# A change to a kernel

A Trainium2 kernel in raw Bass. Each change is traced through the code before it is run; then its result is given, and at the end why.

## The inputs

From the reference program:

~~~python
kernel_name = 'mk_xattn_ffn_d4_seqx_r8_2a48ef'
~~~

The reference program's inputs, by name, type and shape:

~~~text
x: float32 [4, 512, 128]
ctx_1024: float32 [4, 77, 128]
mask_Bx1xSxS2_bk1: bool [4, 1, 512, 77]
mask_BxS2_ik0: int32 [4, 77]
mask_1x1xSxS2_bk0: bool [1, 1, 512, 77]
L0_xattn_Wq: float32 [128, 128]
L0_xattn_bq: float32 [128]
L0_xattn_Wk: float32 [128, 128]
L0_xattn_bk: float32 [128]
L0_xattn_Wv: float32 [128, 128]
L0_xattn_bv: float32 [128]
L0_xattn_Wo: float32 [128, 128]
L0_xattn_bo: float32 [128]
L0_ffn_ln_gamma: float32 [128]
L0_ffn_ln_beta: float32 [128]
L0_ffn_gate_w: float32 [8, 128]
L0_ffn_w1: float32 [8, 256, 128]
L0_ffn_w2: float32 [8, 128, 256]
L1_xattn_q_w: float32 [128, 128]
L1_xattn_q_b: float32 [128]
L1_xattn_k_w: float32 [128, 128]
L1_xattn_k_b: float32 [128]
L1_xattn_v_w: float32 [128, 128]
L1_xattn_v_b: float32 [128]
L1_ffn_Wg: float32 [8, 128, 512]
L1_ffn_Wu: float32 [8, 128, 512]
L1_ffn_Wd: float32 [8, 512, 128]
L2_xattn_Wq: float32 [128, 128]
L2_xattn_Wk: float32 [128, 128]
L2_xattn_Wv: float32 [128, 128]
L2_xattn_Wo: float32 [128, 128]
L2_ffn_w1_shared: float32 [128, 512]
L2_ffn_w2_shared: float32 [512, 128]
L2_ffn_w1_routed: float32 [8, 128, 512]
L2_ffn_w2_routed: float32 [8, 512, 128]
L2_ffn_w_router: float32 [128, 8]
L3_xattn_gamma_media: float32 [128]
L3_xattn_beta_media: float32 [128]
L3_xattn_gamma_lat: float32 [128]
L3_xattn_beta_lat: float32 [128]
L3_xattn_Wq: float32 [128, 1024]
L3_xattn_bq: float32 [1024]
L3_xattn_Wkv: float32 [128, 2048]
L3_xattn_bkv: float32 [2048]
L3_xattn_Wo: float32 [1024, 128]
L3_xattn_bo: float32 [128]
L3_ffn_gate_w: float32 [128, 8]
L3_ffn_w1: float32 [8, 128, 512]
L3_ffn_w3: float32 [8, 128, 512]
L3_ffn_w2: float32 [8, 512, 128]
~~~

## The kernel

This version passes the check below. Parts that the changes do not touch are left out, as marked.

~~~python
import concourse.bass as bass
from concourse import mybir
from contextlib import ExitStack
PHASES = 8
B, S, D = 4, 512, 128
KC = 77
P = 128
NT = B * S // P
TB = 4
NB = NT // TB
EPS = 1e-5
NE = 8
H, HD = 16, 8
HG = 4
NG = H // HG
GW = HG * KC
NCH = 3
CH = -(-GW // NCH)
GWP = NCH * CH
VC = HD + 1
NEG = -1e30
LH, LD = 8, 128
KEYS = S + KC
KP = KC + 1
KW = S + KP
# ... lines 26 to 32 stand in the diff
          f0, f1, f2, f3, xw, xcols, out):
    f32, f32r, bf16 = mybir.dt.float32, mybir.dt.float32r, mybir.dt.bfloat16
    i32, u8 = mybir.dt.int32, mybir.dt.uint8
    ALU = mybir.AluOpType
    ACT = mybir.ActivationFunctionType
    AX = mybir.AxisListType
    ds = bass.ds
    stack = ExitStack()
    with stack:
        def sb(name, shape, dt=f32):
            return stack.enter_context(nc.sbuf_tensor(name, shape, dt))
        def sem(name):
            return stack.enter_context(nc.semaphore(name))
        psum = stack.enter_context(nc.psum_tensor("psum", [P, 8 * 512], f32))
        def bank(n, width=512):
            return psum[:, n * 512:n * 512 + width]
        x = sb("x", [P, NT, D])
        xh = sb("xh", [P, NB * KW], f32r)
        xl = sb("xl", [P, NB * KW], f32r)
# ... lines 52 to 58 stand in the diff
        nhv = sb("nhv", [P, NT])
        seed = sb("seed", [P, NT], i32)
        rstd = sb("rstd", [P, NT])
        rtmp = sb("rtmp", [P, NT])
        rstd2 = sb("rstd2", [P, NT])
        ctxT = sb("ctxT", [P, B * KC])
        aw = sb("aw", [P, 11 * P])
        wqh = sb("wqh", [P, 3 * P], f32r)
# ... lines 67 to 89 stand in the diff
        m1f = shared[:, 1024:1024 + B * KC].rearrange("p (b k) -> p b k", k=KC)
        m2u = shared[:, 1536:1536 + TB * KC // 4].bitcast(u8).rearrange("p (t k) -> p t k", k=KC)
        shifted = [shared[:, s * NG * GW:(s + 1) * NG * GW].rearrange("p (g k) -> p g k", g=NG)
# ... lines 93 to 109 stand in the diff
        combs = [shared[:, s * NT * P:(s + 1) * NT * P] for s in range(3)]
        gw = sb("gw", [P, 3, NE])
        gwg = sb("gwg", [P, NE])
# ... lines 113 to 130 left out
        xwT = shared[:, 4096:4096 + 3 * 512]
        crow = wraw[0:KC, 2048:2048 + B * D].rearrange("k (b d) -> k b d", b=B)
# ... lines 133 to 140 stand in the diff
        xprob = [shared[:, s * KW:s * KW + KEYS] for s in range(XS)]
        wsum = sb("wsum", [P, NT])
        comb = sb("comb", [P, NT, NE])
        combT = shared[0:NE, 0:NT * P]
        one_rows = sb("one_rows", [NT, P])
        comb_dram = [nc.dram_tensor(f"comb_dram{n}", [NE + 1, NT * P], f32, kind="Internal").ap() for n in range(3)]
        x_loaded, ctx_loaded, small_loaded = sem("x_loaded"), sem("ctx_loaded"), sem("small_loaded")
# ... lines 148 to 151 left out
        xn_ready, xT_ps, xh_done, xl_done = sem("xn_ready"), sem("xT_ps"), sem("xh_done"), sem("xl_done")
        x_done = sem("x_done")
        k_ps, k_free, kh_done, kl_done = sem("k_ps"), sem("k_free"), sem("kh_done"), sem("kl_done")
# ... lines 155 to 161 stand in the diff
        o_used, ont_ready, ot_done, out_ready, x_upd = (
            sem("o_used"), sem("ont_ready"), sem("ot_done"), sem("out_ready"), sem("x_upd"))
# ... lines 164 to 178 left out
        stats_done = sem("stats_done")
# ... lines 180 to 183 left out
            def link(self, ins):
                self.n += 1
                ins.then_inc(self.sem, 1)
                self.eng.wait_ge(self.sem, self.base + self.n)
            def enter(self, i, each):
                self.outer, self.each = self.base + self.n, each
                self.base, self.n = i * each + self.outer, 0
            def leave(self, times):
                assert self.n == self.each, (self.n, self.each)
                self.base, self.n = self.outer + times * self.each, 0
# ... lines 194 to 250 left out
        split_before = {item: sum(it[0] != "y" for it in in_order[:j]) for j, item in enumerate(in_order)}
        def score_tile(n):
            return 4 * (n // 5) + n % 5 if n < SLOTS and n % 5 < 4 else None
        def key_cols(b, t):
# ... lines 255 to 260 stand in the diff
            return ap.broadcast_to([n if d == at else size for d, size in enumerate(ap.shape)])
        @block.sync
        def _(sp):
            sp.dma_start(ctxT[:], ctx_t).then_inc(ctx_loaded, 16)
# ... lines 265 to 271 stand in the diff
            sp.dma_start(x[:], x_in.rearrange("b (t p) d -> p (b t) d", p=P)).then_inc(x_loaded, 16)
            sp.dma_start(gw[:], gates.rearrange("p (n e) -> p n e", n=3)).then_inc(late_loaded, 16)
            sp.dma_start(xc[:], xcols).then_inc(late_loaded, 16)
            sp.dma_start(crow, ctx_rows.rearrange("b k d -> k b d")).then_inc(late_loaded, 16)
# ... lines 276 to 282 stand in the diff
                if routed:
                    sp.wait_ge(consts, 1)
                    sp.dma_start(comb_dram[f.route][NE, :].rearrange("(a n) -> a n", n=P), one_rows[:]
                                 ).then_inc(comb_stored, 16)
                if f.index > 1:
                    sp.wait_ge(x_done, weights_free(f))
                else:
                    sp.wait_ge(cols_ps, 1)
                with sp.Fori(0, f.iters) as i:
                    for s in range(f.U):
                        sp.wait_ge(f.split, i * f.U + (s + 1))
# ... lines 294 to 298 left out
                    for s in range(f.U if routed else 0):
                        sp.wait_ge(f.y_used, i * f.NS + (s + 1) * NB)
                        sp.dma_start(combs[s],
                                     comb_dram[f.route][ds(i * f.U + s, 1), :].broadcast_to([P, NT * P])).then_inc(f.cb_in[s], 16)
            sp.wait_ge(x_done, len(phases))
            sp.dma_start(out.rearrange("b (t p) d -> p (b t) d", p=P), x[:]).then_inc(out_stored, 16)
            sp.wait_ge(out_stored, 16)
        @block.gpsimd
        def _(pool):
            st = Steps(pool, pool_step)
            g = nc.gpsimd
            g.memset(ident[:], 0.0)
# ... lines 311 to 330 stand in the diff
            st.link(g.affine_select(out=spread, in_=spread, compare_op=ALU.not_equal, fill=1.0, base=0,
                                    pattern=[[0, HG], [-1, KC]], channel_multiplier=1))
            for j in range(NCH):
                g.affine_select(out=cmask[:, j], in_=cmask[:, j], compare_op=ALU.is_ge, fill=0.0,
                                base=KC - 1 - CH * j, pattern=[[0, NG], [KC, HG]], channel_multiplier=-1)
            st.link(g.affine_select(out=tri[:], in_=tri[:], compare_op=ALU.is_ge, fill=0.0, base=-1,
                                    pattern=[[1, NE], [-1, NE]], channel_multiplier=0))
# ... lines 338 to 341 left out
            def clear_yacc(n):
                pool.wait_ge(xT_ps, NB * (n + 1))
                pool.sem_inc(pool_turn, 1)
                g.memset(yacc, 0.0).then_inc(yacc_zero, 1)
# ... lines 346 to 362 stand in the diff
                        pool.wait_ge(x_rec, m + 1)
                        g.tensor_scalar(xprob[m % XS], xprob[m % XS], xrd[:, z], 1.0, ALU.mult, ALU.mult
                                        ).then_inc(x_norm, 1)
                else:
                    for s in range(f.U):
                        pool.sem_inc(f.split, 1)
# ... lines 369 to 384 left out
        def _(act):
# ... lines 386 to 407 left out
            for n, (kind, f) in enumerate(phases):
# ... lines 409 to 418 left out
                if kind == "wide":
# ... lines 420 to 434 left out
                    def softmax(m):
                        u = m // 4
                        act.wait_ge(xs_max, m + 1)
                        if u >= 2:
                            act.wait_ge(xt_ready, 5 * (u - 1))
                        z = slice(m % XS, m % XS + 1)
                        o = 2 * (m % 2) * 512 + 512 - K0
                        a.activation(xprob[m % XS], psum[:, o:o + KEYS], ACT.Exp,
                                     bias=xnm[:, z], accum_out=xsum[:, z]).then_inc(x_exp, 1)
# ... lines 444 to 450 left out
                    def result(b):
# ... lines 452 to 454 left out
                        a.activation(act_out[b % 2][:], bank(7), ACT.Identity, bias=ycol[:]).then_inc(xo_done, 1)
                    for item in first_items:
                        high(item)
                    for n in range(SLOTS + ATTEND + 2):
# ... lines 459 to 462 left out
                        for item in slot_items[n]:
                            high(item)
                        if n >= ATTEND and (n - ATTEND) % (5 * LH) == 5 * LH - 1:
# ... lines 466 to 499 stand in the diff
                        a.activation(lexp[:], lsub[:], ACT.Exp).then_inc(lexp_ready, 1)
                        for b in range(NB):
# ... lines 502 to 508 left out
                    if f.gated:
                        act.sem_inc(f.g_used, 2)
                    with act.Fori(0, f.iters) as i:
# ... lines 512 to 519 left out
                        def high(k):
                            if f.gated:
                                act.wait_ge(f.hf_done, i * f.NK + (k + 3))
                            else:
                                act.wait_ge(f.g_used, i * f.NK + (k + 1))
                            act.wait_ge(f.h_used, i * f.NK + (f.NK + k - 3))
                            a.activation(hh[k % 4], h_bank(f, k), ACT.Copy).then_inc(f.hh_done, 1)
# ... lines 527 to 532 left out
        def _(dve):
# ... lines 534 to 538 left out
            for l, c in enumerate((0, 2, None)):
# ... lines 540 to 549 left out
                v.tensor_tensor(vall[:, l, :].rearrange("k (b d) -> k b d", b=B),
                                bank(1)[0:KC, :].rearrange("k (b d) -> k b d", b=B),
                                bcast(prows[0:KC, l, :], B, 1), ALU.add).then_inc(v_done, 1)
                dve.wait_ge(kh_done, l + 1)
                v.tensor_tensor(kl[:, l, :], kf, kh[:, l, :].bitcast(f32), ALU.subtract).then_inc(kl_done, 1)
            dve.wait_ge(wq_hi, 1)
            for l, c in enumerate((0, 4, 7)):
                ins = v.tensor_tensor(wql[:, l * P:(l + 1) * P], aw[:, c * P:(c + 1) * P],
# ... lines 558 to 571 stand in the diff
            dve.wait_ge(late_loaded, 48)
            st.link(v.tensor_scalar(gwg[:], gw[:, 0, :], pcols[:, 4:5], None, ALU.mult))
# ... lines 574 to 578 left out
            v.tensor_scalar(betaB[:], betaB[:], pcols[:, 5:6], None, ALU.mult).then_inc(gate_done, 1)
# ... lines 580 to 624 left out
            for n, (kind, f) in enumerate(phases):
# ... lines 626 to 663 left out
                    if b + 2 < NB:
                        normalise(b + 2)
# ... lines 666 to 672 stand in the diff
                            hi, lw = ((ah, al), (bh, bl))[j]
                            v.scalar_tensor_tensor(lw[:, c], bank(4 + 2 * r + j), 1.0 if j else LD ** -0.5,
# ... lines 675 to 749 stand in the diff
                        what, k, t = item
                        if what == "y":
                            dve.wait_ge(yT_ps, NB * FF[7] + k + 1)
                            xb = x[:, k * TB:(k + 1) * TB, :]
# ... lines 754 to 756 left out
                            dve.sem_inc(pj_lo, 1)
# ... lines 758 to 831 left out
                        def low(k):
                            if f.gated:
                                dve.wait_ge(f.g_used, i * f.NK + (k + 3))
                                dve.wait_ge(f.u_ready, i * f.NK + (k + 1))
                                v.tensor_tensor(h_bank(f, k), act_out[k % 2][:], h_bank(f, k), ALU.mult
                                                ).then_inc(f.hf_done, 1)
# ... lines 838 to 869 left out
        def _(pe):
            mm = nc.tensor.matmul
            def mm3(dst, lh, ll, rh, rl, start=True, stop=True):
                mm(dst, ll, rh, start=start, stop=False)
                mm(dst, lh, rl, start=False, stop=False)
                return mm(dst, lh, rh, start=False, stop=stop)
# ... lines 876 to 929 left out
            for n, (kind, f) in enumerate(phases):
                for b in range(NB):
                    pe.wait_ge(xn_ready, NB * n + b + 1)
                    for t in range(TB):
                        ins = nc.tensor.transpose(bank(b)[:, t * P:(t + 1) * P], xn[:, b * TB + t, :], ident[:])
                    ins.then_inc(xT_ps, 1)
# ... lines 936 to 1027 stand in the diff
                    def project(item):
                        what, k, t = item
                        j = place[item]
# ... lines 1031 to 1049 left out
                    def scores(m):
                        u, qt = m // 4, m % 4
                        b = u // LH
                        if qt == 0:
                            pe.wait_ge(pj_lo, place[("q", u, 0)] + 1)
                        if m >= 2:
                            pe.wait_ge(x_exp, m - 1)
                        q = slice(qt * P, (qt + 1) * P)
                        o = 2 * (m % 2)
                        for dst, c in ((bank(o)[:, 512 - K0:512], slice(b * KW, b * KW + K0)),
                                       (bank(o + 1, KW - K0), slice(b * KW + K0, (b + 1) * KW))):
                            ins = mm3(dst, wqx[u % 3][:, q], wqxl[u % 3][:, q], xh[:, c], xl[:, c])
                        ins.then_inc(xs_ready, 1)
                    def turn(k):
                        u, j = k // 5, k % 5
                        if j == 0:
                            pe.wait_ge(x_norm, 4 * u + 4)
                        if k >= 2:
                            pe.wait_ge(xt_lo, k - 1)
                        r = key_rows(j)
                        for qt in range(4):
                            ins = nc.tensor.transpose(
                                bank(5 + k % 2)[r, qt * P:(qt + 1) * P],
                                xprob[(4 * u + qt) % XS][:, j * P:j * P + r.stop], ident[:])
                        ins.then_inc(xt_ready, 1)
# ... lines 1075 to 1214 left out
~~~

## The check

Each version is built for the chip and then run in the instruction-level simulator with its race detector on. The run must end, and the outputs must be finite and agree with the reference within bounds. A version can fail by a data race, a semaphore race, a deadlock, NaN or inf, wrong values, a read of memory that it has not written, or a refusal by the build. The simulator fills memory that was never written with NaN and refuses most reads of bytes that still belong to an earlier tile.

## Change 1, to the kernel above

~~~diff
--- before.py
+++ after.py
@@ -26,7 +26,7 @@
 K0 = 296
 NU = LH * NB
 XS = 8
-CREDIT = 4096
+KS = 96
 class Experts:
     pass
 def build(nc, x_in, ctx_t, ctx_rows, mask0, mask1, mask2, attn_w, cols, rows, gates,
@@ -52,7 +52,6 @@
         xn = sb("xn", [P, NT, D])
         ident = sb("ident", [P, P])
         identb = sb("identb", [P, P], bf16)
-        ones_row = sb("ones_row", [1, P])
         stats = sb("stats", [P, NT, 6])
         mv = sb("mv", [P, NT, 2])
         vpe = sb("vpe", [P, NT])
@@ -67,23 +66,21 @@
         wql = sb("wql", [P, 3 * P], f32r)
         pcols = sb("pcols", [P, 8])
         prows = sb("prows", [P, 3, D])
-        worow = sb("worow", [1, D])
-        kh = sb("kh", [P, 3, B * KC], f32r)
-        kl = sb("kl", [P, 3, B * KC], f32r)
+        bo = sb("bo", [P, D])
+        k3 = sb("k3", [P, 3 * NG * B * KC], f32r)
         vall = sb("vall", [KC, 3, B * D])
-        hmask = sb("hmask", [P, H])
+        hm32 = sb("hm32", [KS, HG])
         cmask = sb("cmask", [CH, NCH, NG, HG])
         spreadp = sb("spreadp", [KC, GWP])
         spread = spreadp[:, 0:GW].rearrange("k (h c) -> k h c", h=HG)
         kb = sb("kb", [P, 10 * S], f32r)
-        kbh = [kb[:, s * H * KC:(s + 1) * H * KC] for s in range(2)]
-        kbl = [kb[:, (2 + s) * H * KC:(3 + s) * H * KC] for s in range(2)]
+        kst = kb[0:KS, 0:B * NG * GW].rearrange("r (b g h k) -> r b g h k", b=B, g=NG, h=HG)
         vx = [sb(f"vx{s}", [CH, NCH, H, VC]) for s in range(2)]
-        qh = [sb(f"qh{s}", [P, S], f32r) for s in range(2)]
-        ql = [sb(f"ql{s}", [P, S], f32r) for s in range(2)]
-        maskneg = sb("maskneg", [P, 3, NT, KC], bf16)
+        qh = sb("qh", [P, S], f32r)
+        ql = sb("ql", [P, S], f32r)
+        maskneg = sb("maskneg", [P, NT + 2 * TB, KC], bf16)
         seen = sb("seen", [P, B])
-        smax = sb("smax", [P, 2, HG])
+        smax = sb("smax", [P, 2, 2 * HG])
         shared = sb("shared", [P, 3 * NT * P])
         m0u = shared[:, 0:NT * KC // 4].bitcast(u8).rearrange("p (t k) -> p t k", k=KC)
         m1i = shared[:, 512:512 + B * KC].bitcast(i32).rearrange("p (b k) -> p b k", k=KC)
@@ -93,17 +90,18 @@
                    for s in range(2)]
         probs = [shared[:, 2 * NG * GW + s * NG * GWP:2 * NG * GW + (s + 1) * NG * GWP]
                  .rearrange("p (g k) -> p g k", g=NG) for s in range(2)]
-        pT = [sb(f"pT{s}", [CH, NCH * P]) for s in range(2)]
+        act_out = [sb(f"act_out{s}", [P, 512]) for s in range(2)]
+        pT = [sb(f"pT{s}", [CH, NCH * P])[:, :] for s in range(2)] + [act_out[s][0:CH, 0:NCH * P] for s in range(2)]
         rden = sb("rden", [P, H])
         onorm = [sb(f"onorm{s}", [P, H, HD]) for s in range(2)]
         wraw = sb("wraw", [P, 3072])
         kf = wraw[:, 2560:2560 + B * KC]
         wh = sb("wh", [P, 3072], f32r)
         wl = sb("wl", [P, 3072], f32r)
-        act_out = [sb(f"act_out{s}", [P, 512]) for s in range(2)]
-        qf = act_out[0][:, :]
-        oT = sb("oT", [P, P])[:, :]
+        oT = [act_out[s][:, 384:512] for s in range(2)]
+        kh, kl = wh[:, 0:3 * B * KC].rearrange("p (l k) -> p l k", l=3), wl[:, 0:3 * B * KC].rearrange("p (l k) -> p l k", l=3)
         hhl = sb("hhl", [P, 8 * 512], f32r)
+        qst = [hhl[0:KS, s * NG * S:(s + 1) * NG * S].rearrange("r (g q) -> r g q", g=NG) for s in range(2)]
         hh = [hhl[:, s * 512:(s + 1) * 512] for s in range(4)]
         hl = [hhl[:, (4 + s) * 512:(5 + s) * 512] for s in range(4)]
         yacc = xn[:, :, :].rearrange("p t d -> p (t d)")
@@ -133,8 +131,8 @@
         med = sb("med", [P, B * KC])
         xg = [shared[:, XS * KW + s * 512:XS * KW + (s + 1) * 512] for s in range(2)]
         vo = [[wh[:, 0:5 * 512], wl[:, 0:5 * 512]], [kb[:, 0:5 * 512], kb[:, 5 * 512:10 * 512]]]
-        wqx = [qh[0][:], qh[1][:], kh[:, :, :].rearrange("p l k -> p (l k)")[:, 0:S]]
-        wqxl = [ql[0][:], ql[1][:], kl[:, :, :].rearrange("p l k -> p (l k)")[:, 0:S]]
+        wqx = [qh[:, :], k3[:, 0:S], k3[:, S:2 * S]]
+        wqxl = [ql[:, :], k3[:, 2 * S:3 * S], k3[:, 3 * S:4 * S]]
         xsum = sb("xsum", [P, XS])
         xnm = sb("xnm", [P, XS])
         xrd = sb("xrd", [P, XS])
@@ -155,7 +153,8 @@
         v_ps, v_done = sem("v_ps"), sem("v_done")
         wq_hi, wq_lo = sem("wq_hi"), sem("wq_lo")
         mask_done = sem("mask_done")
-        q_ps, q_evac, qh_done, q_ready = sem("q_ps"), sem("q_evac"), sem("qh_done"), sem("q_ready")
+        q_ps, qh_done, q_ready, qst_in = sem("q_ps"), sem("qh_done"), sem("q_ready"), [sem(f"qst_in{s}") for s in range(2)]
+        k3_in, bo_added = [sem(f"k3_in{l}") for l in range(3)], sem("bo_added")
         vx_ps, vx_ready, kb_ready = sem("vx_ps"), sem("vx_ready"), sem("kb_ready")
         s_ready, s_used, p_ready = sem("s_ready"), sem("s_used"), sem("p_ready")
         pt_ready, pt_done, pv_done = sem("pt_ready"), sem("pt_done"), sem("pv_done")
@@ -255,6 +254,20 @@
             return slice(b * KW + t * P, b * KW + (t + 1) * P) if t < 4 else slice(b * KW + S, b * KW + S + KC)
         def key_rows(t):
             return slice(0, P if t < 4 else KC)
+        NSTEP = 2 * NT
+        DRAIN = 10
+        def prep_after(n):
+            return n // 8 + 1 if n % 8 == 1 and n // 8 + 1 < B else None
+        ring = {("q", 0): 0}
+        for n in range(NSTEP):
+            ring[("s", n)] = len(ring)
+            if prep_after(n) is not None:
+                ring[("q", prep_after(n))] = len(ring)
+        in_ring = {r: item for item, r in ring.items()}
+        def queries_stacked(eng, nth):
+            eng.wait_ge(qst_in[nth % 2], 16 * 12 * (nth // 2 + 1))
+        def mask_of(l, t):
+            return t if l == 0 else NT + t // TB if l == 1 else NT + TB + t % TB
         block = stack.enter_context(nc.Block())
         def bcast(ap, n, at):
             ap = ap.unsqueeze(at)
@@ -265,7 +278,7 @@
             sp.dma_start(aw[:], attn_w).then_inc(ctx_loaded, 16)
             sp.dma_start(pcols[:], cols).then_inc(small_loaded, 16)
             sp.dma_start(prows[:, 0:2, :], bcast(rows[0:2, :], P, 0)).then_inc(small_loaded, 16)
-            sp.dma_start(worow[:], rows[2:3, :]).then_inc(small_loaded, 16)
+            sp.dma_start(bo[:], rows[2:3, :].broadcast_to([P, D])).then_inc(small_loaded, 16)
             sp.dma_start(m0u, mask0.rearrange("b o (t p) k -> p (b o t) k", p=P)).then_inc(mask_loaded, 16)
             sp.dma_start(m1i, bcast(mask1, P, 0)).then_inc(mask_loaded, 16)
             sp.dma_start(m2u, mask2.rearrange("b o (t p) k -> p (b o t) k", p=P)).then_inc(mask_loaded, 16)
@@ -276,7 +289,25 @@
             for r in range(2):
                 sp.dma_start(xwraw[r].rearrange("p (e n) -> p e n", e=4),
                              xw[r * 4:(r + 1) * 4, :, :].rearrange("e p n -> p e n")).then_inc(xw_in[r], 16)
+            for l in range(3):
+                sp.wait_ge(kl_done, l + 1)
+                for j, src in enumerate((kh, kh, kl)):
+                    for g in range(NG):
+                        c = (l * NG + g) * B * KC
+                        sp.dma_start(k3[32 * j:32 * (j + 1), c:c + B * KC].bitcast(f32),
+                                     src[32 * g:32 * (g + 1), l, :].bitcast(f32)).then_inc(k3_in[l], 16)
+            def stack_queries(l):
+                for b in range(B):
+                    sp.wait_ge(q_ready, B * l + b + 1)
+                    if b >= 2:
+                        sp.wait_ge(s_ready, NSTEP * l + 8 * (b - 1))
+                    for j, src in enumerate((qh, ql, qh)):
+                        for g in range(NG):
+                            sp.dma_start(qst[b % 2][32 * j:32 * (j + 1), g, :].bitcast(f32),
+                                         src[32 * g:32 * (g + 1), :].bitcast(f32)).then_inc(qst_in[b % 2], 16)
             for kind, f in phases:
+                if kind == "attn":
+                    stack_queries(f)
                 if kind != "ffn":
                     continue
                 routed = f.route is not None
@@ -311,20 +342,22 @@
             g.memset(identb[:], 0.0)
             for w in (xh, xl):
                 g.memset(w[:, NT * P:].bitcast(f32), 0.0)
-            g.memset(ones_row[:], 1.0)
             g.memset(one_rows[:], 1.0)
-            g.memset(hmask[:], 1.0)
+            g.memset(hm32[:], 1.0)
             g.memset(cmask[:], 1.0)
             g.memset(spreadp[:], 0.0)
             g.memset(prows[:, 2, :], 0.0)
             st.link(g.memset(tri[:], 1.0))
             for m in (ident, identb):
-                g.affine_select(out=m[:], in_=m[:], compare_op=ALU.not_equal, fill=1.0, base=0,
-                                pattern=[[-1, P]], channel_multiplier=1)
-            st.link(g.affine_select(out=hmask[:], in_=hmask[:], compare_op=ALU.is_ge, fill=0.0, base=0,
-                                    pattern=[[-HD, H]], channel_multiplier=1))
-            g.affine_select(out=hmask[:], in_=hmask[:], compare_op=ALU.is_ge, fill=0.0, base=HD - 1,
-                            pattern=[[HD, H]], channel_multiplier=-1)
+                ins = g.affine_select(out=m[:], in_=m[:], compare_op=ALU.not_equal, fill=1.0, base=0,
+                                      pattern=[[-1, P]], channel_multiplier=1)
+            st.link(ins)
+            for j in range(3):
+                hm = hm32[32 * j:32 * (j + 1), :]
+                st.link(g.affine_select(out=hm, in_=hm, compare_op=ALU.is_ge, fill=0.0, base=0,
+                                        pattern=[[-HD, HG]], channel_multiplier=1))
+                st.link(g.affine_select(out=hm, in_=hm, compare_op=ALU.is_ge, fill=0.0, base=HD - 1,
+                                        pattern=[[HD, HG]], channel_multiplier=-1))
             for j in range(NCH):
                 g.affine_select(out=cmask[:, j], in_=cmask[:, j], compare_op=ALU.is_ge, fill=0.0,
                                 base=CH * j, pattern=[[0, NG], [-KC, HG]], channel_multiplier=1)
@@ -346,17 +379,19 @@
             for n, (kind, f) in enumerate(phases):
                 if kind == "attn":
                     l = f
-                    pool.wait_ge(kl_done, l + 1)
-                    with pool.Fori(0, 2) as i:
-                        for s in range(2):
-                            it = i + 2 * l
-                            pool.wait_ge(s_ready, it * 32 + (CREDIT + 16 * (s + 1) - 32))
-                            for src, dst in ((kh, kbh), (kl, kbl)):
-                                ins = g.tensor_tensor(
-                                    out=dst[s].rearrange("p (h k) -> p h k", h=H),
-                                    in0=bcast(src[:, l, ds(i * 2 * KC + s * KC, KC)].bitcast(f32), H, 1),
-                                    in1=bcast(hmask[:], KC, 2), op=ALU.mult)
-                            ins.then_inc(kb_ready, 1)
+                    pool.wait_ge(k3_in[l], 16 * 12)
+                    if l:
+                        pool.wait_ge(s_ready, NSTEP * l)
+                    for b in range(B):
+                        k = k3[0:KS, l * NG * B * KC:(l + 1) * NG * B * KC].bitcast(f32).rearrange(
+                            "r (g b k) -> r g b k", g=NG, b=B)[:, :, b, :]
+                        g.tensor_tensor(out=kst[:, b], in0=bcast(k, HG, 2), in1=bcast(bcast(hm32[:], NG, 1), KC, 3),
+                                        op=ALU.mult).then_inc(kb_ready, 1)
+                    if l == 0:
+                        for b in range(B):
+                            pool.wait_ge(xn_ready, b + 1)
+                            xb = x[:, b * TB:(b + 1) * TB, :]
+                            g.tensor_tensor(out=xb, in0=xb, in1=bcast(bo[:], TB, 1), op=ALU.add).then_inc(bo_added, 1)
                 elif kind == "wide":
                     for m in range(4 * NU):
                         z = slice(m % XS, m % XS + 1)
@@ -466,34 +501,43 @@
                             result((n - ATTEND) // (5 * LH))
                 if kind == "attn":
                     l, lo = f, (0 if f == 0 else 1)
-                    with act.Fori(0, 2) as i:
-                        it, io = i + 2 * l, i + 2 * lo
-                        def prep(s):
-                            act.wait_ge(q_evac, it * 2 + (s + 1))
-                            a.activation(qh[s][:], qf, ACT.Copy).then_inc(qh_done, 1)
-                        def copy_pT(n):
-                            act.wait_ge(pt_ready, it * 32 + (n + 1))
-                            if n >= 2:
-                                act.wait_ge(pv_done, it * 32 + (n - 1))
-                            a.activation(pT[n % 2][:], bank(2 + n % 2, NCH * P)[0:CH, :], ACT.Copy
-                                         ).then_inc(pt_done, 1)
-                        def copy_oT(t):
-                            act.wait_ge(ont_ready, io * 8 + (t + 1))
-                            a.activation(oT, bank(6)[:, 0:P], ACT.Copy).then_inc(ot_done, 1)
-                        prep(0)
-                        for t in range(8 + 2):
-                            if t == 2:
-                                prep(1)
-                            for gr in range(NG):
-                                if 1 <= t < 9:
-                                    copy_pT(4 * (t - 1) + gr)
-                                if gr == 1 and t >= 2 and l != 1:
-                                    copy_oT(t - 2)
-                            if t < 8:
-                                act.wait_ge(s_used, it * 32 + (CREDIT + 4 * t + 4))
-                                a.activation(probs[t % 2][:, :, 0:GW], shifted[t % 2][:], ACT.Exp
-                                             ).then_inc(p_ready, 1)
-                        act.wait_ge(x_upd, it * 8 + 8)
+                    def high(b):
+                        act.wait_ge(q_ps, B * l + b + 1)
+                        if b or l:
+                            queries_stacked(act, B * l + b - 1)
+                        o = 2 * (ring[("q", b)] % 2)
+                        if l < 2:
+                            ins = a.activation(qh[:], bank(o), ACT.Identity, bias=pcols[:, 2 * l:2 * l + 1])
+                        else:
+                            ins = a.activation(qh[:], bank(o), ACT.Copy)
+                        ins.then_inc(qh_done, 1)
+                    def softmax(n):
+                        act.wait_ge(s_used, NSTEP * l + n + 1)
+                        if n >= 4:
+                            act.wait_ge(pt_ready, 2 * (NSTEP * l + n - 3))
+                        t, g = n // 2, slice(2 * (n % 2), 2 * (n % 2) + 2)
+                        a.activation(probs[t % 2][:, g, 0:GW], shifted[t % 2][:, g, :], ACT.Exp).then_inc(p_ready, 1)
+                    def copy_pT(k):
+                        act.wait_ge(pt_ready, 2 * NSTEP * l + k + 1)
+                        if k >= 4:
+                            act.wait_ge(pv_done, 2 * NSTEP * l + k - 3)
+                        a.activation(pT[k % 4], bank(4 + k % 2, NCH * P)[0:CH, :], ACT.Copy).then_inc(pt_done, 1)
+                    def copy_oT(t):
+                        act.wait_ge(ont_ready, NT * lo + t + 1)
+                        if t >= 2:
+                            act.wait_ge(out_ready, NT * lo + t - 1)
+                        a.activation(oT[t % 2], bank(7)[:, t % 2 * 256:t % 2 * 256 + P], ACT.Copy).then_inc(ot_done, 1)
+                    high(0)
+                    for n in range(NSTEP + DRAIN):
+                        if 1 <= n <= NSTEP:
+                            softmax(n - 1)
+                        if 0 <= n - 2 < NSTEP:
+                            copy_pT(2 * (n - 2))
+                            copy_pT(2 * (n - 2) + 1)
+                        if n % 2 and 0 <= (n - 5) // 2 < NT and l != 1:
+                            copy_oT((n - 5) // 2)
+                        if n < NSTEP and prep_after(n) is not None:
+                            high(prep_after(n))
                 if kind == "ffn":
                     if f.route is not None:
                         act.wait_ge(lsub_ready, f.route + 1)
@@ -558,14 +602,11 @@
                                       wqh[:, l * P:(l + 1) * P].bitcast(f32), ALU.subtract)
             ins.then_inc(wq_lo, 1)
             dve.wait_ge(mask_loaded, 48)
-            v.tensor_scalar(maskneg[:, 0], m0u, NEG, None, ALU.mult)
+            v.tensor_scalar(maskneg[:, 0:NT], m0u, NEG, None, ALU.mult)
             st.link(v.tensor_scalar(m1f, m1i, 0.0, None, ALU.is_gt))
             v.tensor_reduce(seen[:], m1f, AX.X, ALU.min)
-            for b in range(B):
-                v.tensor_scalar(maskneg[:, 1, b * TB:(b + 1) * TB], bcast(m1f[:, b], TB, 1), NEG, None, ALU.mult)
-            for b in range(B):
-                ins = v.tensor_scalar(maskneg[:, 2, b * TB:(b + 1) * TB], m2u, -NEG, NEG, ALU.mult, ALU.add)
-            st.link(ins)
+            v.tensor_scalar(maskneg[:, NT:NT + TB], m1f, NEG, None, ALU.mult)
+            st.link(v.tensor_scalar(maskneg[:, NT + TB:NT + 2 * TB], m2u, -NEG, NEG, ALU.mult, ALU.add))
             st.link(v.tensor_scalar(seen[:], seen[:], -1.0, 1.0, ALU.mult, ALU.add))
             st.link(v.reciprocal(rden[:, 0:B], seen[:]))
             v.tensor_tensor(seen[:], seen[:], rden[:, 0:B], ALU.mult).then_inc(mask_done, 1)
@@ -666,7 +707,6 @@
                 if kind == "attn":
                     l, lo = f, (0 if f == 0 else 1)
                     if l == 0:
-                        dve.sem_inc(s_used, CREDIT)
                         dve.wait_ge(ab_hi, 4)
                         for r, j in ((1, 1), (0, 0), (0, 1), (1, 0)):
                             c = slice(r * 512, (r + 1) * 512)
@@ -675,75 +715,71 @@
                                                    hi[:, c].bitcast(f32), ALU.mult, ALU.subtract).then_inc(ab_lo, 1)
                     for s in range(2):
                         st.link(v.memset(probs[s][:, :, GW:GWP], 0.0))
-                    per = 8 * (4 + 1) + (8 if l == 1 else 0)
-                    with dve.Fori(0, 2) as i:
-                        st.enter(i, per)
-                        it, io = i + 2 * l, i + 2 * lo
-                        def prep(s):
-                            dve.wait_ge(q_ps, it * 2 + (s + 1))
-                            if s:
-                                dve.wait_ge(q_ready, it * 2 + s)
-                            if l < 2:
-                                ins = v.tensor_scalar(qf, bank(7), pcols[:, 2 * l:2 * l + 1], None, ALU.add)
-                            else:
-                                ins = v.tensor_copy(qf, bank(7))
-                            ins.then_inc(q_evac, 1)
-                            dve.wait_ge(qh_done, it * 2 + (s + 1))
-                            v.tensor_tensor(ql[s][:], qf, qh[s][:].bitcast(f32), ALU.subtract).then_inc(q_ready, 1)
-                            dve.wait_ge(vx_ps, it * 2 + (s + 1))
-                            v.tensor_tensor(
-                                vx[s][:, :, :, 0:HD].rearrange("r j h d -> r (j h) d"),
-                                bank(7)[0:CH, 0:NCH * D].rearrange("r (n d) -> r n d", d=HD),
-                                bcast(cmask[:].rearrange("r j g h -> r (j g h)"), HD, 2),
-                                ALU.mult).then_inc(vx_ready, 1)
-                        def shift(n):
-                            dve.wait_ge(s_ready, it * 32 + (CREDIT + n + 1))
-                            s3 = bank(n % 2, GW).rearrange("p (h k) -> p h k", h=HG)
-                            st.link(v.tensor_reduce(smax[:, n % 2, :], s3, AX.X, ALU.max))
-                            v.tensor_tensor(shifted[(n // 4) % 2][:, n % 4, :].rearrange("p (h k) -> p h k", h=HG),
-                                            s3, bcast(smax[:, n % 2, :], KC, 2), ALU.subtract).then_inc(s_used, 1)
-                        def norm(t):
-                            dve.wait_ge(pv_done, it * 32 + (4 * t + 4))
-                            o3 = bank(4 + t % 2, H * VC).rearrange("p (h c) -> p h c", h=H)
-                            st.link(v.reciprocal(rden[:], o3[:, :, HD:VC].rearrange("p h c -> p (h c)")))
-                            if l == 1:
-                                st.link(v.tensor_scalar(rden[:], rden[:], seen[:, ds(2 * i + (t // 4), 1)], None, ALU.mult))
-                            if t >= 2 and l != 1:
-                                dve.wait_ge(ont_ready, io * 8 + (t - 1))
-                            ins = v.tensor_tensor(onorm[t % 2][:], o3[:, :, 0:HD], bcast(rden[:], HD, 2), ALU.mult)
-                            ins.then_inc(o_used, 1)
-                            if l == 1:
-                                dve.wait_ge(o_used, it * 8 + (t + 1))
-                                xt = x[:, ds(i * 8 + t, 1), :]
-                                v.tensor_tensor(xt, xt, onorm[t % 2][:].rearrange("p h d -> p (h d)").unsqueeze(1),
-                                                ALU.add).then_inc(x_upd, 1)
-                        def tile_stats(t):
-                            dve.wait_ge(x_upd, it * 8 + (t + 1))
-                            v.bn_stats(stats[:, ds(i * 8 + t, 1), :].rearrange("p t c -> p (t c)"),
-                                       x[:, ds(i * 8 + t, 1), :].rearrange("p t c -> p (t c)")).then_inc(stats_done, 1)
-                        def update(t):
-                            dve.wait_ge(out_ready, io * 8 + (t + 1))
-                            xt = x[:, ds(i * 8 + t, 1), :]
-                            v.tensor_tensor(xt, xt, bank(6)[:, P:2 * P].unsqueeze(1), ALU.add).then_inc(x_upd, 1)
-                        prep(0)
-                        for t in range(8 + (2 if l != 1 else 1)):
-                            if t == 2:
-                                prep(1)
-                            if t < 8:
-                                if t >= 2:
-                                    dve.wait_ge(p_ready, it * 8 + (t - 1))
-                                for gr in range(NG):
-                                    shift(4 * t + gr)
-                            if l == 1 and 2 <= t:
-                                tile_stats(t - 2)
-                            if 1 <= t < 9:
-                                norm(t - 1)
-                            if t >= 3 and l != 1:
-                                tile_stats(t - 3)
-                            if t >= 2 and l != 1:
-                                update(t - 2)
-                        tile_stats(7)
-                    st.leave(2)
+                    def low(b):
+                        o = 2 * (ring[("q", b)] % 2)
+                        dve.wait_ge(qh_done, B * l + b + 1)
+                        if l < 2:
+                            ins = v.scalar_tensor_tensor(ql[:], bank(o), pcols[:, 2 * l:2 * l + 1],
+                                                         qh[:].bitcast(f32), ALU.add, ALU.subtract)
+                        else:
+                            ins = v.tensor_tensor(ql[:], bank(o), qh[:].bitcast(f32), ALU.subtract)
+                        ins.then_inc(q_ready, 1)
+                        dve.wait_ge(vx_ps, B * l + b + 1)
+                        if b >= 2:
+                            dve.wait_ge(pv_done, 2 * NSTEP * l + 16 * (b - 1))
+                        v.tensor_tensor(
+                            vx[b % 2][:, :, :, 0:HD].rearrange("r j h d -> r (j h) d"),
+                            bank(o + 1)[0:CH, 0:NCH * D].rearrange("r (n d) -> r n d", d=HD),
+                            bcast(cmask[:].rearrange("r j g h -> r (j g h)"), HD, 2),
+                            ALU.mult).then_inc(vx_ready, 1)
+                    def shift(n):
+                        t, g = n // 2, slice(2 * (n % 2), 2 * (n % 2) + 2)
+                        o = 2 * (ring[("s", n)] % 2)
+                        dve.wait_ge(s_ready, NSTEP * l + n + 1)
+                        s4 = psum[:, o * 512:(o + 2) * 512].rearrange("p (g k) -> p g k", g=2)[:, :, 0:GW].rearrange(
+                            "p g (h k) -> p g h k", h=HG)
+                        top = smax[:, n % 2, :].rearrange("p (g h) -> p g h", g=2)
+                        st.link(v.tensor_reduce(top, s4, AX.X, ALU.max))
+                        if n >= 4:
+                            dve.wait_ge(p_ready, NSTEP * l + n - 3)
+                        v.tensor_tensor(shifted[t % 2][:, g, :].rearrange("p g (h k) -> p g h k", h=HG),
+                                        s4, bcast(top, KC, 3), ALU.subtract).then_inc(s_used, 1)
+                    def norm(t):
+                        dve.wait_ge(pv_done, 2 * NSTEP * l + 4 * t + 4)
+                        o3 = bank(6)[:, t % 2 * 256:t % 2 * 256 + H * VC].rearrange("p (h c) -> p h c", h=H)
+                        st.link(v.reciprocal(rden[:], o3[:, :, HD:VC].rearrange("p h c -> p (h c)")))
+                        if l == 1:
+                            st.link(v.tensor_scalar(rden[:], rden[:], seen[:, t // TB:t // TB + 1], None, ALU.mult))
+                        if t >= 2 and l != 1:
+                            dve.wait_ge(ont_ready, NT * lo + t - 1)
+                        v.tensor_tensor(onorm[t % 2][:], o3[:, :, 0:HD], bcast(rden[:], HD, 2), ALU.mult
+                                        ).then_inc(o_used, 1)
+                    def update(t):
+                        if l == 0 and t % TB == 0:
+                            dve.wait_ge(bo_added, t // TB + 1)
+                        if l == 1:
+                            dve.wait_ge(o_used, NT * l + t + 1)
+                            y = onorm[t % 2][:].rearrange("p h d -> p (h d)")
+                        else:
+                            dve.wait_ge(out_ready, NT * lo + t + 1)
+                            y = bank(7)[:, t % 2 * 256 + P:t % 2 * 256 + 2 * P]
+                        v.tensor_tensor(x[:, t, :], x[:, t, :], y, ALU.add).then_inc(x_upd, 1)
+                    def tile_stats(t):
+                        dve.wait_ge(x_upd, NT * l + t + 1)
+                        v.bn_stats(stats[:, t, :], x[:, t, :]).then_inc(stats_done, 1)
+                    behind = 5 if l == 1 else 7
+                    low(0)
+                    for n in range(NSTEP + DRAIN):
+                        if n % 2 and 0 <= (n - 5) // 2 < NT:
+                            norm((n - 5) // 2)
+                        if n < NSTEP:
+                            shift(n)
+                            if prep_after(n) is not None:
+                                low(prep_after(n))
+                        if n % 2 and 0 <= (n - behind) // 2 < NT:
+                            update((n - behind) // 2)
+                        if n % 2 and 0 <= (n - behind - 2) // 2 < NT:
+                            tile_stats((n - behind - 2) // 2)
                     dve.sem_inc(x_done, 1)
                 elif kind == "wide":
                     def low(item):
@@ -936,92 +972,92 @@
                 if kind == "attn":
                     l, lo = f, (0 if f == 0 else 1)
                     if l == 0:
-                        pe.sem_inc(s_ready, CREDIT)
                         pe.wait_ge(ab_lo, 4)
                         pe.wait_ge(wq_lo, 1)
                         pe.wait_ge(mask_done, 1)
                     pe.wait_ge(xl_done, NB * (n + 1))
-                    with pe.Fori(0, 2) as i:
-                        it, io = i + 2 * l, i + 2 * lo
-                        def prep(s):
-                            if s:
-                                pe.wait_ge(vx_ready, it * 2 + s)
-                            cur = ds(i * 1024 + s * 512, 512)
-                            w = slice(l * P, (l + 1) * P)
-                            mm3(bank(7), wqh[:, w], wql[:, w], xh[:, cur], xl[:, cur]).then_inc(q_ps, 1)
-                            pe.wait_ge(q_evac, it * 2 + (s + 1))
-                            for j in range(NCH):
-                                ins = mm(bank(7)[0:CH, j * D:(j + 1) * D], spreadp[:, j * CH:(j + 1) * CH],
-                                         vall[:, l, ds(i * 2 * D + s * D, D)], start=True, stop=True)
-                            ins.then_inc(vx_ps, 1)
-                        def scores(n):
-                            t, gr = n // 4, n % 4
-                            s, tq = t // 4, t % 4
-                            if tq == 0 and gr == 0:
-                                pe.wait_ge(q_ready, it * 2 + (s + 1))
-                                pe.wait_ge(kb_ready, it * 2 + (s + 1))
-                            pe.wait_ge(s_used, it * 32 + (CREDIT + n - 1))
-                            q = slice(tq * P, (tq + 1) * P)
-                            w = slice(gr * GW, (gr + 1) * GW)
-                            dst = bank(n % 2, GW)
-                            mm3(dst, qh[s][:, q], ql[s][:, q], kbh[s][:, w], kbl[s][:, w], stop=False)
-                            mm(dst.rearrange("p (h k) -> p h k", h=HG), identb[:],
-                               maskneg[:, l, ds(i * 8 + t, 1), :].broadcast_to([P, HG, KC]),
-                               start=False, stop=True).then_inc(s_ready, 1)
-                        def transp(n):
-                            t, gr = n // 4, n % 4
-                            if gr == 0:
-                                pe.wait_ge(p_ready, it * 8 + (t + 1))
-                            if n >= 2:
-                                pe.wait_ge(pt_done, it * 32 + (n - 1))
-                            for j in range(NCH):
-                                ins = nc.tensor.transpose(bank(2 + n % 2)[0:CH, j * P:(j + 1) * P],
-                                                          probs[t % 2][:, gr, j * CH:(j + 1) * CH], ident[:])
-                            ins.then_inc(pt_ready, 1)
-                        def values(n):
-                            t, gr = n // 4, n % 4
-                            if t % 4 == 0 and gr == 0:
-                                pe.wait_ge(vx_ready, it * 2 + (t // 4 + 1))
-                            if gr == 0 and t >= 2:
-                                pe.wait_ge(o_used, it * 8 + (t - 1))
-                            pe.wait_ge(pt_done, it * 32 + (n + 1))
-                            for j in range(NCH):
-                                ins = mm(bank(4 + t % 2)[:, gr * HG * VC:(gr + 1) * HG * VC],
-                                         pT[n % 2][:, j * P:(j + 1) * P],
-                                         vx[t // 4][:, j, gr * HG:(gr + 1) * HG, :].rearrange("r h c -> r (h c)"),
-                                         start=(j == 0), stop=(j == NCH - 1))
-                            ins.then_inc(pv_done, 1)
-                        def turn(t):
-                            pe.wait_ge(o_used, it * 8 + (t + 1))
-                            if t >= 1:
-                                pe.wait_ge(x_upd, it * 8 + t)
-                            nc.tensor.transpose(bank(6)[:, 0:P], onorm[t % 2][:].rearrange("p h d -> p (h d)"),
-                                                ident[:]).then_inc(ont_ready, 1)
-                        def project(t):
-                            pe.wait_ge(ot_done, io * 8 + (t + 1))
-                            wo = aw[:, (3 if l == 0 else 10) * P:(4 if l == 0 else 11) * P]
-                            ins = mm(bank(6)[:, P:2 * P], oT, wo, start=True, stop=(l != 0))
-                            if l == 0:
-                                ins = mm(bank(6)[:, P:2 * P], ones_row[:], worow[:], start=False, stop=True)
-                            ins.then_inc(out_ready, 1)
-                        prep(0)
-                        for t in range(8 + 2):
-                            if t == 2:
-                                prep(1)
-                            for gr in range(NG):
-                                if t < 8:
-                                    scores(4 * t + gr)
-                                if 1 <= t < 9:
-                                    transp(4 * (t - 1) + gr)
-                                    if gr:
-                                        values(4 * (t - 1) + gr - 1)
-                                if gr == 1 and t >= 2 and l != 1:
-                                    turn(t - 2)
-                            if 1 <= t < 9:
-                                values(4 * (t - 1) + 3)
-                            if t >= 2 and l != 1:
-                                project(t - 2)
-                        pe.wait_ge(x_upd, it * 8 + 8)
+                    def ring_bank(item):
+                        r = ring[item]
+                        if r >= 2:
+                            what, k = in_ring[r - 2]
+                            if what == "s":
+                                pe.wait_ge(s_used, NSTEP * l + k + 1)
+                            else:
+                                pe.wait_ge(vx_ready, B * l + k + 1)
+                        return 2 * (r % 2)
+                    def prep(b):
+                        o = ring_bank(("q", b))
+                        w, c = slice(l * P, (l + 1) * P), slice(b * S, (b + 1) * S)
+                        mm3(bank(o), wqh[:, w], wql[:, w], xh[:, c], xl[:, c]).then_inc(q_ps, 1)
+                        for j in range(NCH):
+                            ins = mm(bank(o + 1)[0:CH, j * D:(j + 1) * D], spreadp[:, j * CH:(j + 1) * CH],
+                                     vall[:, l, b * D:(b + 1) * D], start=True, stop=True)
+                        ins.then_inc(vx_ps, 1)
+                    def scores(n):
+                        t, b = n // 2, n // 8
+                        o = ring_bank(("s", n))
+                        if n % 8 == 0:
+                            queries_stacked(pe, B * l + b)
+                            pe.wait_ge(kb_ready, B * l + b + 1)
+                        for j in range(2):
+                            g = 2 * (n % 2) + j
+                            dst = bank(o + j, GW)
+                            mm(dst, qst[b % 2][:, g, t % TB * P:(t % TB + 1) * P],
+                               kst[:, b, g].rearrange("r h k -> r (h k)"), start=True, stop=False)
+                            ins = mm(dst.rearrange("p (h k) -> p h k", h=HG), identb[:],
+                                     bcast(maskneg[:, mask_of(l, t), :], HG, 1), start=False, stop=True)
+                        ins.then_inc(s_ready, 1)
+                    def turn(k):
+                        n, t, g = k // 2, k // 4, k % 4
+                        if k % 2 == 0:
+                            pe.wait_ge(p_ready, NSTEP * l + n + 1)
+                        if k >= 2:
+                            pe.wait_ge(pt_done, 2 * NSTEP * l + k - 1)
+                        for j in range(NCH):
+                            ins = nc.tensor.transpose(bank(4 + k % 2)[0:CH, j * P:(j + 1) * P],
+                                                      probs[t % 2][:, g, j * CH:(j + 1) * CH], ident[:])
+                        ins.then_inc(pt_ready, 1)
+                    def values(k):
+                        t, g, b = k // 4, k % 4, k // 16
+                        if k % 16 == 0:
+                            pe.wait_ge(vx_ready, B * l + b + 1)
+                        if g == 0 and t >= 2:
+                            pe.wait_ge(o_used, NT * l + t - 1)
+                        pe.wait_ge(pt_done, 2 * NSTEP * l + k + 1)
+                        o = t % 2 * 256 + g * HG * VC
+                        for j in range(NCH):
+                            ins = mm(bank(6)[:, o:o + HG * VC], pT[k % 4][:, j * P:(j + 1) * P],
+                                     vx[b % 2][:, j, g * HG:(g + 1) * HG, :].rearrange("r h c -> r (h c)"),
+                                     start=(j == 0), stop=(j == NCH - 1))
+                        ins.then_inc(pv_done, 1)
+                    def turn_out(t):
+                        pe.wait_ge(o_used, NT * l + t + 1)
+                        if t >= 2:
+                            pe.wait_ge(x_upd, NT * l + t - 1)
+                        nc.tensor.transpose(bank(7)[:, t % 2 * 256:t % 2 * 256 + P],
+                                            onorm[t % 2][:].rearrange("p h d -> p (h d)"), ident[:]).then_inc(ont_ready, 1)
+                    def project(t):
+                        pe.wait_ge(ot_done, NT * lo + t + 1)
+                        wo = aw[:, (3 if l == 0 else 10) * P:(4 if l == 0 else 11) * P]
+                        o = t % 2 * 256 + P
+                        mm(bank(7)[:, o:o + P], oT[t % 2], wo, start=True, stop=True).then_inc(out_ready, 1)
+                    prep(0)
+                    for n in range(NSTEP + DRAIN):
+                        if n < NSTEP:
+                            scores(n)
+                        if 0 <= n - 2 < NSTEP:
+                            turn(2 * (n - 2))
+                            turn(2 * (n - 2) + 1)
+                        if n % 2 and 0 <= (n - 5) // 2 < NT and l != 1:
+                            turn_out((n - 5) // 2)
+                        if 0 <= n - 3 < NSTEP:
+                            values(2 * (n - 3))
+                            values(2 * (n - 3) + 1)
+                        if n % 2 == 0 and 0 <= (n - 6) // 2 < NT and l != 1:
+                            project((n - 6) // 2)
+                        if n < NSTEP and prep_after(n) is not None:
+                            prep(prep_after(n))
+                    pe.wait_ge(x_upd, NT * (l + 1))
                 elif kind == "wide":
                     pe.wait_ge(xl_done, NB * (n + 1))
                     pe.wait_ge(med_lo, 1)
~~~

### Trace

1. Hunks in diff order.
 - Constants: `CREDIT` goes, `KS = 96` arrives.
 - SBUF: `ones_row`, `worow`, `hmask` and one `qh`/`ql` pair go. `bo`, `k3` and `hm32` come. `kst` lies in `kb`, `qst` in `hhl`, `kh`/`kl` in `wh`/`wl`, `pT[2:4]` and `oT` in `act_out`. `maskneg` shrinks.
 - Wide aliases: `wqx`/`wqxl` move to `qh`/`ql` and `k3`.
 - Semaphores: `q_evac` goes; `qst_in`, `k3_in` and `bo_added` come.
 - Helpers: `ring`, `queries_stacked`, `mask_of`.
 - SP: `bo` load, `k3` stacking, `stack_queries`.
 - Pool: `hm32` masks, `kst` products, `bo` added to `x`.
 - ACT, DVE and PE attention loops are unrolled. Banks 0-3 are a ring, 4-5 hold transposes, 6 holds values in two halves, 7 holds the output in two halves.

2. Space and extents. `k3` has 3·4·308 = 3696 columns, 14784 bytes; `bo` adds 512. Removed are `kh`/`kl` (7392), one `qh`/`ql` pair (4096), 3696 of `maskneg`, and `oT`, `ones_row`, `worow` (1536). The total falls. `kst` needs 4·4·308 = 4928 of 5120 columns. Two `qst` of 2048 fill `hhl` exactly. `pT[2]` ends at column 3·128 = 384, where `oT` starts.

3. Operands and values. `qst` rows are (qh, ql, qh) and `k3` rows are (kh, kh, kl), so one 96-row product gives qh·kh + ql·kh + qh·kl. `hm32` keeps rows 8h..8h+7 of each 32-row block, matching heads 4g+h. The product writes [96, 4, 4, 77] with both inputs broadcast to that shape. Each VectorE instruction in `low` and `shift` has one PSUM tensor input, which the PSUM rules allow.

4. Score ring. Order: q0=0, s0=1, s1=2, q1=3, s2=4. `scores(3)` has r=5 and waits `vx_ready` for q1, after both reads of that pair. `scores(2)` waits `s_used` for s1. Middle: s10 is r=13 and waits on s9; s11 is r=14 and waits on q2. The entry uses of banks 0-3 follow `pe.wait_ge(xl_done, NB * (n + 1))`. The ring holds.

5. Does `low(2)` deadlock? On DVE at n=9 it waits `pv_done` 16, that is `values(15)`, at PE n=10. There `scores(10)` needs `s_used` of s9, whose shift precedes `low(2)`. `turn(17)` needs `copy_pT(16)` at ACT n=10, and ACT's `high(2)` needs only `prep(2)` and the stack of query 1. `values(15)` is reached. `low(3)` at n=17 repeats the pattern. The last `project(15)` is at n=36, `update(15)` at 37 and `tile_stats(15)` at 39, all below 42.

6. Are `qst_in` waits unambiguous? Batches b and b+2 share a semaphore. SP issues b+2 only after `q_ready` of b+2 and `s_ready` of 8(b+1); both follow waits on stack b's full 192 increments. Each wait asks for whole batches, so no partial count can meet it.

7. `probs`, `shifted`, `pT`. `softmax(n)` waits `pt_ready` 2(n-3), the turns of n-4. `shift(n)` waits `p_ready` n-3. `copy_pT(k)` waits `pv_done` k-3. These are the previous users of each slot.

8. Bank 6. `norm(t)` reads `bank(6)[:, t % 2 * 256:t % 2 * 256 + H * VC]` on VectorE; `values(4t+4)` writes the other half on TensorE. The writer's direct wait is `pe.wait_ge(o_used, NT * l + t - 1)` with its own tile, so for tile t+1 it covers only norms up to t-1. Does another wait order them? Both stand at n = 2t+5. For l = 0 and 2, `turn_out(t)` comes just before `values` on PE and waits `o_used` t+1, which closes it.

9. For l = 1 `turn_out` is skipped by `and l != 1`. Take t=1, n=7. PE passes `scores(7)` (needs `s_used` through s5), `turn(10)` and `turn(11)` (need `p_ready` 6, `pt_done` 10), then `values(8)`, tile 2: `o_used` 1 (norm 0), `pt_done` 9. None requires norm 1, which VectorE begins at the same n once `pv_done` reaches 8. So TensorE writes bank 6 columns 0 on while VectorE reads columns 256 on. The Trainium skill's PSUM page says a TensorE write and a VectorE access to one bank and quadrant collide even at disjoint columns.

10. Bank 7, l = 0. `update(t)` reads columns `t % 2 * 256 + P` on VectorE at n=2t+7. `turn_out(t+1)` at the same n writes the other half. Its waits are `o_used` t+2 and, for t+1 ≥ 2, `x_upd` t, covering updates 0..t-1 only. With t=0: `turn_out(1)` at n=7 waits `o_used` 2 alone; norm 1 precedes `update(0)` on VectorE. Nothing orders `update(0)` against the transpose. The removed `turn` had `pe.wait_ge(x_upd, it * 8 + t)`, which covered every earlier update of the bank. This conflict occurs in the very first attention phase. Also `copy_oT(1)` on ScalarE can read bank 7 while `update(0)` reads it; `copy_oT(1)` waits only `ont_ready` 2.

11. Is `update(0)` perhaps always earlier? It needs `out_ready` 1, from `project(0)` at PE n=6, and follows `shift(7)` on VectorE, while the transpose starts as soon as norm 1 finishes. `shift(7)` holds two large instructions, so `update(0)` is likely not the earlier.

12. `kh`/`kl` in `wh`/`wl`. The `k3` copies for l = 1, 2 are awaited only by Pool in those phases. A split writing `wh` earlier could race those reads, but its lines are left out, so this stays open.

13. `bo`. Pool adds to `x` after `xn_ready` b+1, and VectorE's `update` waits `bo_added` at t%4 = 0. That orders the two writers. The load of `bo` is counted on `small_loaded`; whether Pool waits for it directly is in omitted lines, though reaching `k3_in` implies kl is done.

14. Weighing. Arithmetic, ring, credits and space hold. The halves of banks 7 and 6 are shared between engines with waits that guard addresses, not banks. Bank 7 in the first attention phase is met first; bank 6 at l = 1 follows. The forecast is a PSUM bank conflict, with the `wh` aliasing as a second possible race of the same class.

Verdict before the run: it fails with a data race (chance of passing: 24 in 100).

### Result

The version failed with a data race.

~~~text
PsumBankConflict: PSUM bank conflict (core 0): DVE READ(psum) and the earlier PE WRITE(psum) both use PSUM bank 7, partitions 0-31, and nothing orders them: the earlier instruction is PE instruction #194 and engine DVE is only synchronized with PE instructions through #187.
Prior Instruction I-8682 :  PE Matmult wait:S[o_used]>=2 out=[dt.float32@psum_set+3840:[[4096, 128], [1, 128]]] in=[dt.float32@ident_set:[[128, 128], [1, 128]], dt.float32@onorm1_set:[[128, 128], [1, 128]]] start_tensor_calc=True stop_tensor_calc=True is_transpose=True tile_size=(128, 128) tile_position=(0, 0)  update:S[ont_ready]++1
Current Instruction I-4546 : DVE TensorTensor wait:S[out_ready]>=1 out=[dt.float32@x_set:[[2048, 128], [1, 128]]] in=[dt.float32@x_set:[[2048, 128], [1, 128]], dt.float32@psum_set+3712:[[4096, 128], [1, 128]]] op=AluOpType.add  update:S[x_upd]++1
~~~

## Trying a fix

Step 10: I-8682, offset 3840, is `turn_out(1)` behind `o_used`>=2; I-4546, offset 3712, is `update(0)`, both bank 7. Steps 9 and 12 show bank 6 and likely `wh`. The transpose must follow every earlier update; `update` must therefore precede `low`, which awaits later PE work.

~~~diff
--- before.py
+++ after.py
@@ -380,5 +380,6 @@
                 if kind == "attn":
                     l = f
-                    pool.wait_ge(k3_in[l], 16 * 12)
+                    for k3_sem in k3_in[l:]:
+                        pool.wait_ge(k3_sem, 16 * 12)
                     if l:
                         pool.wait_ge(s_ready, NSTEP * l)
@@ -773,10 +774,10 @@
                         if n % 2 and 0 <= (n - 5) // 2 < NT:
                             norm((n - 5) // 2)
+                        if n % 2 and 0 <= (n - behind) // 2 < NT:
+                            update((n - behind) // 2)
                         if n < NSTEP:
                             shift(n)
                             if prep_after(n) is not None:
                                 low(prep_after(n))
-                        if n % 2 and 0 <= (n - behind) // 2 < NT:
-                            update((n - behind) // 2)
                         if n % 2 and 0 <= (n - behind - 2) // 2 < NT:
                             tile_stats((n - behind - 2) // 2)
@@ -1022,6 +1023,6 @@
                         if k % 16 == 0:
                             pe.wait_ge(vx_ready, B * l + b + 1)
-                        if g == 0 and t >= 2:
-                            pe.wait_ge(o_used, NT * l + t - 1)
+                        if g == 0 and t >= 1:
+                            pe.wait_ge(o_used, NT * l + t)
                         pe.wait_ge(pt_done, 2 * NSTEP * l + k + 1)
                         o = t % 2 * 256 + g * HG * VC
@@ -1033,6 +1034,6 @@
                     def turn_out(t):
                         pe.wait_ge(o_used, NT * l + t + 1)
-                        if t >= 2:
-                            pe.wait_ge(x_upd, NT * l + t - 1)
+                        if t >= 1:
+                            pe.wait_ge(x_upd, NT * l + t)
                         nc.tensor.transpose(bank(7)[:, t % 2 * 256:t % 2 * 256 + P],
                                             onorm[t % 2][:].rearrange("p h d -> p (h d)"), ident[:]).then_inc(ont_ready, 1)
~~~

Bank 7 becomes one chain: transpose, copy, projection, update, next transpose. Bank 6 gets norm(t-1) before tile t. At n=9 `update(1)` needs only `project(1)` from PE n=8, so the new wait closes no cycle with `low(2)`. Pool now awaits all `k3` copies before `wh` can likely be rewritten through the weight loads. The remaining risk is a later phase whose aliases stand in left-out lines. Chance of passing: 66 in 100.

The patched version passed the check.

The run confirms that the four hunks together pass the check; the patched version was not run on a chip. It cures the fault by ordering whole banks. The column halves of bank 7 stay, but `update(t)` no longer overlaps the next transpose. No run tested the bank 6 hunk alone; the `k3_in` hunk rests on left-out lines that write `wh`, so its need is unproven.

## Why change 1 failed

The rule is the skill's PSUM page and the message together: two engines must not use one bank and quadrant at once, whatever the columns. Before the change, the old `turn` waited for `x_upd` at `it * 8 + t`, and value tiles alternated between banks 4 and 5.

A chip could be harmed too, whenever the two accesses overlap in time: the page reports `PSUM_COLLISION`, with wrong data in colliding reads.

The trace in hindsight. Step 10 decided it, naming the message's exact pair and the wait that the old `turn` had.

Step 5 is false in "`turn(17)` needs `copy_pT(16)` at ACT n=10": its wait is `pt_done` 16, met by copies 0 to 15, so it needs `copy_pT(15)` at ACT n=9. The no-deadlock conclusion stands.

Step 11 says too much in "the transpose starts as soon as norm 1 finishes": on PE it also stands behind `scores(7)`, `turn(10)` and `turn(11)`. The missing order does not depend on this.

Step 9's bank 6 fault at l = 1 follows from the code but was not reached. In the patched version `values` waits for `o_used` at `NT * l + t`, the norm of the tile just before.

Steps 12 and 13 rested on left-out lines. The patched version makes Pool wait for all the `k3` copies in the first attention phase. It leaves the `bo` load as it was, and the race detector reported nothing there; whether Pool waits for that load directly still rests on left-out lines.

To carry over. When two tiles are packed into column halves of one PSUM bank, check that any two accesses by different engines to one quadrant of that bank are ordered, directly or through a chain of waits. This holds across the halves, and for a VectorE read against a ScalarE read too. If a wait is tightened for this, check also that the awaited instruction does not stand behind one that needs later TensorE work.
